# A change to a kernel

A Trainium2 kernel in raw Bass. Each change is traced through the code before it is run; then its result is given, and at the end why.

## The inputs

The reference program's inputs, by name, type and shape:

~~~text
x: float32 [12500, 256]
src: int32 [200000]
dst: int32 [200000]
L0_gnn_eps: float32 [1]
L0_gnn_W1: float32 [256, 512]
L0_gnn_b1: float32 [512]
L0_gnn_W2: float32 [512, 256]
L0_gnn_b2: float32 [256]
L0_gnn_gamma: float32 [256]
L0_gnn_beta: float32 [256]
L0_ffn_gate_w: float32 [256, 8]
L0_ffn_gate_b: float32 [8]
L0_ffn_w1: float32 [8, 256, 1024]
L0_ffn_b1: float32 [8, 1024]
L0_ffn_w2: float32 [8, 1024, 256]
L0_ffn_b2: float32 [8, 256]
~~~

## The kernel

This version passes the check below. Parts that the changes do not touch are left out, as marked.

~~~python
from contextlib import ExitStack
from dataclasses import dataclass
import numpy as np
import concourse.bass as bass
from concourse import mybir
ALU = mybir.AluOpType
ACT = mybir.ActivationFunctionType
AX = mybir.AxisListType
RMAX = bass.bass_isa.ReduceOp.max
F32 = mybir.dt.float32
F16 = mybir.dt.float16
I32 = mybir.dt.int32
P = 128
N = 12500
D = 256
NE = 200000
NX = 8
F = 1024
CAP = -(-5 * N // (4 * NX))
DK = D // P
H1 = 2 * D
H1C = H1 // P
FC = F // P
QT = 4
QN = QT * P
NQ = -(-N // QN)
NB = NQ * QT
ET = -(-NE // P)
EFULL = NE // P
# ... lines 30 to 36 stand in the diff
FIRST = tuple(sum(sum(tiles) for tiles in UNIT_TILES[:u]) for u in range(NU + 1))
HT = FIRST[NU]
PHASES = []
GROUP_OF = []
_tile = _group = 0
for _end, _g in GROUPS:
    PHASES.append((_tile, _end - _tile, _g, _group))
    GROUP_OF += [_group + i // _g for i in range(_end - _tile)]
    _group += (_end - _tile) // _g
    _tile = _end
HG = _group
SINGLE = 40 * RG
NG = -(-(ET - HT) // GT)
NIT = -(-NG // RG)
EP = HT + NG * GT
PT = 4
NP = EP // PT
PAD_DST = NB * P - QN + 255
HI = 98
KEY = HI * TW
OH = KEY + P
CW = P + 8
XK = 4
SLOTS = QN * -(-CAP // QN)
SG = SLOTS // QN
ROW = D + 12
R5 = 5
X_SCALE, W_SCALE, MID_SCALE = 2.0 ** 10, 2.0 ** 8, 2.0 ** 4
EPS = 1e-5
SKIP = float(1 << 24)
assert NQ % R5 == 0 and D == 2 * P and PAD_DST >= N
assert EP % PT == 0 and HT % PT == 0 and HI * P >= N and KEY <= 2 * D
MIX = 4
PIECES = 2
TILES, MIXED = {}, {}
_at, _tile = 0, 0
for _u, _all in enumerate(UNIT_TILES):
    for _n in _all:
        TILES[_at] = range(_tile, _tile + _n)
        _tile += _n
        _at += 1
    for _i in range(MIX):
# ... lines 79 to 91 stand in the diff
for _g in range(NG):
    if not BOUNDS or closed_before(_g) != BOUNDS[-1][2]:
        BOUNDS.append([_g, _g + 1, closed_before(_g)])
    BOUNDS[-1][1] = _g + 1
CONSTS = 6 + len(BOUNDS)
IDLE = NB - 2 + P * P
def walk(engine, stages, count, ring):
    def step(s):
        for stage, lag in stages:
            if 0 <= s - lag < count:
                stage(s - lag, (s - lag) % ring, (s - lag) // ring)
    for s in range(ring):
        step(s)
    with engine.Fori(1, count // ring - 1) as it:
        for j in range(ring):
            for stage, lag in stages:
                stage(it * ring + j - lag, (j - lag) % ring, it if j >= lag else it - 1)
    for s in range(count - ring, count + max(lag for _, lag in stages)):
        step(s)
def wait_count(engine, sem, value, register, step=1):
    if isinstance(value, int):
        engine.wait_ge(sem, value)
    else:
        engine.wait_ge(sem, register)
        engine.reg_add(register, register, step)
def counter(engine, name, start):
    register = engine.alloc_register(name)
    engine.reg_mov(register, start)
    return register
def at(q, n=1):
    return bass.ds(q * n, n)
def kernel_program(nc, x, src, dst, src_tail, dst_tail, eps, W1, b1, W2, b2, gamma, beta, gate_w, gate_b,
                   w1, xb1, w2, xb2, out):
    table = nc.dram_tensor("table", (P, NB, 2 * D), F16, kind="Internal").ap()
    rows_of = nc.dram_tensor("rows_of", (P, EP), I32, kind="Internal").ap()
    targets = nc.dram_tensor("targets", (P, EP), I32, kind="Internal").ap()
    buf = nc.dram_tensor("slot_rows", (NX * SLOTS, ROW), F32, kind="Internal").ap()
    with ExitStack() as whole:
        def keep(name, shape, dt):
            return whole.enter_context(nc.sbuf_tensor(name, shape, dt))
        ident = keep("ident", [P, P], F32)
        epsc = keep("epsc", [P, 1], F32)
        w1f = keep("w1f", [P, DK, F], F32)
        w2f = keep("w2f", [P, FC, D], F32)
        b1f = keep("b1f", [P, FC], F32)
        with ExitStack() as gnn:
            def hold(name, shape, dt):
                return gnn.enter_context(nc.sbuf_tensor(name, shape, dt))
            nodes = hold("nodes", [P, NQ, QT * D], F32)
            stats = hold("stats", [P, DK, NQ * 6], F32)
            gam = hold("gam", [P, DK], F32)
            bet = hold("bet", [P, DK], F32)
            with ExitStack() as edges:
                def lend(name, shape, dt):
                    return edges.enter_context(nc.sbuf_tensor(name, shape, dt))
                plan = Plan(
                    cold=lend("cold", [P, NG * GT], F32), key=lend("key", [P, HT], F32), low=lend("low", [P, HT], F32),
                    words=lend("words", [P, NG], I32), cols=lend("cols", [P, HG], I32),
                    unit=lend("unit", [P, NU], I32), least=lend("least", [P, NG], F32),
                    above=lend("above", [P, NG], F32), below=lend("below", [P, NG], F32),
                    upper=lend("upper", [P, NU], F32), lower=lend("lower", [P, NU], F32),
                    general=lend("general", [P, 1], I32), base=lend("base", [P, NB], F32),
                    iota=lend("iota", [P, KEY], F16), ring=lend("ring", [P, 2 * P], F16),
                    selfs=lend("selfs", [P, 1], F32), counts=lend("counts", [P, HI, CW], F16))
                W1s = lend("W1s", [P, DK, H1], F32)
                W2s = lend("W2s", [P, H1C, D], F32)
                b1s = lend("b1s", [P, H1C], F32)
                b2s = lend("b2s", [P, DK], F32)
                stage_norm(nc, x, src, dst, src_tail, dst_tail, eps, W1, b1, W2, b2, gamma, beta, table, rows_of,
                           targets, ident, epsc, nodes, plan, w1f, w2f, W1s, W2s, b1s, b2s, gam, bet)
                stage_edges(nc, table, rows_of, targets, buf, ident, nodes, plan, stats, w1f, w2f, W1, W2, W1s, W2s, b1s,
                            b2s)
            stage_route(nc, x, gate_w, gate_b, buf, out, ident, epsc, nodes, stats, gam, bet, w1, xb1, w2,
                        w1f, w2f, b1f)
        stage_experts(nc, buf, w1, xb1, w2, xb2, out, ident, w1f, w2f, b1f)
@dataclass
class Plan:
    cold: object
    key: object
    low: object
# ... lines 172 to 187 left out
def stage_norm(nc, x, src, dst, src_tail, dst_tail, eps, W1, b1, W2, b2, gamma, beta, table, rows_of, targets,
               ident, epsc, nodes, plan, w1f, w2f, W1s, W2s, b1s, b2s, gam, bet):
    with ExitStack() as ctx:
# ... lines 191 to 221 left out
        WRONGS = (HT - 1, HG, HT - 16, NG, NU, 1, SINGLE)
# ... lines 223 to 238 left out
        with nc.Block() as block_:
            @block_.sync
            def _(sp):
                def load(q, j, rnd):
                    if not (isinstance(rnd, int) and rnd == 0):
                        sp.wait_ge(s_xn, q - R5 + 1)
                    if isinstance(q, int) and q == NQ - 1:
                        sp.dma_start(xin[:, j, 0, :], x[q * QN:q * QN + P, :]).then_inc(s_x[j], 16)
                        sp.dma_start(xin[0:N - q * QN - P, j, 1, :], x[q * QN + P:N, :]).then_inc(s_x[j], 16)
                    else:
                        sp.dma_start(xin[:, j, :, :],
                                     x[at(q, QN), :].rearrange("(t p) d -> p t d", p=P)).then_inc(s_x[j], 16)
# ... lines 251 to 263 left out
                for it in range(1, NQ // R5 - 1):
                    for j in range(R5):
                        store(it * R5 + j - R5, j, it - 1)
                        load(it * R5 + j, j, it)
# ... lines 268 to 271 left out
                for q in range(NQ - R5, NQ):
                    store(q - R5, q % R5, q // R5 - 1)
                    load(q, q % R5, q // R5)
                for q in range(NQ - R5, NQ):
                    store(q, q % R5, q // R5)
                for j in range(R5):
                    sp.wait_ge(s_tab[j], 16 * (NQ // R5))
                sp.wait_ge(s_kept, 32)
            @block_.gpsimd
            def _(pool):
# ... lines 282 to 305 left out
            def _(act):
# ... lines 307 to 326 left out
                walk(act, [(std, 0), (parts, 1)], NQ, R5)
                act.wait_ge(s_w, 64)
            @block_.vector
            def _(dve):
# ... lines 331 to 342 left out
                def stat(q, j, rnd):
                    if isinstance(q, int) and q == NQ - 1:
# ... lines 345 to 390 left out
                def windows():
# ... lines 392 to 412 left out
                    also(nc.vector.scalar_tensor_tensor(out=wrong[6], in0=block8[:, 1, 0:SINGLE], scalar=-float(P - 4),
                                                        in1=block8[:, 0, 0:SINGLE], op0=ALU.add, op1=ALU.add))
# ... lines 415 to 470 left out
                def ranges(q, j, rnd):
# ... lines 472 to 477 left out
                    if q == NQ - R5:
                        windows()
                    if q == NQ - R5 + 1:
                        words()
                    if q == NQ - R5 + 2:
                        columns()
                walk(dve, [(stat, 0), (norm, 1), (low, 2), (ranges, 0)], NQ, R5)
                dve.wait_ge(s_rng, link[0])
def stage_edges(nc, table, rows_of, targets, buf, ident, nodes, plan, stats, w1f, w2f, W1, W2, W1s, W2s, b1s,
                b2s):
    with ExitStack() as ctx:
# ... lines 489 to 495 left out
        BANKS = 4
        LAST = P * -(-(N - (NQ - 1) * QN) // P)
# ... lines 498 to 500 left out
        OWN = NQ // 2
# ... lines 502 to 508 left out
        hT = sb("e_hT", [P, DK, QN], F32)
        hrow = hT[:, :, :].rearrange("p k (t d) -> p (k t) d", d=D)
        mid = sb("e_mid", [P, H1C, QN], F32)
# ... lines 512 to 518 left out
        up = psum("e_up", [P, 2, QN], F32)
# ... lines 520 to 524 left out
        s_hot, s_rel, s_sum, s_add, s_flush = sem("e_hot_s"), sem("e_rel_s"), sem("e_sum"), sem("e_add"), sem("e_flush")
        s_hrow, s_turn, s_hT, s_up, s_mid, s_down, s_h2 = (
            sem("e_hrow_s"), sem("e_turn"), sem("e_hT_s"), sem("e_up_s"), sem("e_mid_s"), sem("e_down_s"),
# ... lines 528 to 535 left out
        def block_no(number):
            return at(nc.s_assert_within(number, 0, NB - 1, skip_runtime_bounds_check_because="stage_norm makes it"))
        def group_no(number):
            return at(nc.s_assert_within(number, 0, NG - 1, skip_runtime_bounds_check_because="an iteration's group"))
# ... lines 540 to 545 left out
        def quads_at(n, r):
            return [q for q in ORDER[:-1] if AT[q] == (n, r)]
# ... lines 548 to 562 left out
        with nc.Block() as block:
            @block.sync
            def _(sp):
# ... lines 566 to 596 left out
            def _(pool):
# ... lines 598 to 620 left out
                with pool.Fori(0, SINGLE // RG):
# ... lines 622 to 627 left out
                with pool.Fori(0, NG // RG - SINGLE // RG - 1):
# ... lines 629 to 634 left out
                for r in range(NG % RG):
                    pool.wait_ge(s_idx[r], 16 * (NG // RG) + 16)
                    pool.wait_ge(s_free, NG - NG % RG + r + 1 - RG - SINGLE)
                    gather(r)
            @block.tensor
            def _(pe):
                turn = counter(pe, "turn", 1)
# ... lines 642 to 644 left out
                with pe.If(general_rounds(pe) > 0):
                    with pe.Fori(0, general_rounds(pe)) as g:
                        first, end_ = block_range(pe, pe.value_load(ranges_of[0:1, at(g)], min_val=0, max_val=1 << 14))
                        pe.wait_ge(s_pgot, g * (16 * PT) + 16 * PT)
                        with pe.Fori(first, end_):
                            pe.wait_ge(s_phot, turn)
                            pe.wait_ge(s_padd, turn)
                            pe.reg_add(turn, turn, 1)
# ... lines 653 to 658 left out
                        pe.wait_ge(s_psum, pe.snap(pe.snap(turn) - 1))
                        pe.sem_inc(s_pfree, 1)
                    pe.reg_mov(turn, 1)
# ... lines 662 to 664 left out
                def gathered_once(number):
# ... lines 666 to 668 left out
                    pe.wait_ge(s_add, number + 1)
# ... lines 670 to 675 left out
                def gathered(n, r):
# ... lines 677 to 680 left out
                    with pe.Fori(0, left):
                        place = pe.snap(turn) % 2
                        pe.wait_ge(s_hot, turn)
                        pe.wait_ge(s_add, turn)
                        pe.reg_add(turn, turn, 1)
# ... lines 686 to 691 left out
                    pe.wait_ge(s_sum, turn)
                    pe.sem_inc(s_free, 1)
                def count(t):
                    group = GROUP_OF[t]
                    pe.wait_ge(s_tall, t + 1)
                    nc.tensor.matmul(tally[:, group % BANKS, 0:KEY], tall[:, t % OR, KEY:OH], tall[:, t % OR, 0:KEY],
                                     start=(t == GROUP_OF.index(group)), stop=(group not in GROUP_OF[t + 1:])
# ... lines 699 to 708 left out
                def quad(q, width=QN):
                    k = ORDER.index(q)
                    if k > 0:
                        pe.wait_ge(s_h2, k * DK)
                    pe.wait_ge(s_hrow, k + 1)
                    for c in range(DK):
                        for t in range(QT):
                            ins = nc.tensor.transpose(up[:, c, t * P:(t + 1) * P],
                                                      hrow[:, t, c * P:(c + 1) * P], ident[:, :])
                    ins.then_inc(s_turn, 1)
                    pe.wait_ge(s_hT, k + 1)
                    for c in range(H1C):
                        if c >= 2:
                            pe.wait_ge(s_mid, k * H1C + (c - 1))
                        for j in range(DK):
                            ins = nc.tensor.matmul(up[:, c % 2, 0:width], W1s[:, j, c * P:(c + 1) * P],
                                                   hT[:, j, 0:width], start=(j == 0), stop=(j == DK - 1))
                        ins.then_inc(s_up, 1)
                    pe.wait_ge(s_mid, k * H1C + H1C)
                    for c in range(DK):
                        for j in range(H1C):
                            ins = nc.tensor.matmul(up[:, c, 0:width], W2s[:, j, c * P:(c + 1) * P], mid[:, j, 0:width],
                                                   start=(j == 0), stop=(j == H1C - 1))
                    ins.then_inc(s_down, 1)
                pe.reg_mov(turn, SINGLE + 1)
                pe.wait_ge(s_w, 32)
                for n in range(NIT):
                    for r in range(RG):
                        for t in tiles_at(n, r):
                            count(t)
                        if n * RG + r < SINGLE:
# ... lines 740 to 744 left out
                        for q in quads_at(n, r):
                            quad(q)
                quad(NQ - 1, LAST)
            @block.scalar
            def _(act):
# ... lines 750 to 763 left out
                def quad(q, width=QN):
                    k = ORDER.index(q)
                    act.wait_ge(s_turn, k + 1)
                    nc.scalar.activation(hT[:, :, 0:width], up[:, :, 0:width], ACT.Identity).then_inc(s_hT, 1)
                    for c in range(H1C):
                        act.wait_ge(s_up, k * H1C + (c + 1))
                        nc.scalar.activation(mid[:, c, 0:width], up[:, c % 2, 0:width], ACT.Relu,
                                             bias=b1s[:, c:c + 1]).then_inc(s_mid, 1)
                    act.wait_ge(s_down, k + 1)
                    for c in range(DK):
                        nc.scalar.activation(nodes[:, q, c * QN:c * QN + width], up[:, c, 0:width], ACT.Identity,
                                             bias=b2s[:, c:c + 1]).then_inc(s_h2, 1)
                blank(0)
                for n in range(NIT):
                    if n in SPREAD and SPREAD[n] + 1 < NU:
                        blank(SPREAD[n] + 1)
                    for r in range(RG):
                        for q in quads_at(n, r):
                            quad(q)
                quad(NQ - 1, LAST)
            @block.vector
            def _(dve):
                turn = counter(dve, "turn", 1)
# ... lines 787 to 789 left out
                for q in range(OWN, NQ):
# ... lines 791 to 793 left out
                dve.wait_ge(s_own2, NQ - OWN)
                def one_hot(rows, number, place, tiles, s_made):
                    nc.vector.tensor_scalar(rel[:, place, 0:tiles], rows, plan.base[:, block_no(number)], None,
                                            ALU.subtract).then_inc(s_made, 1)
                    dve.wait_ge(s_made, turn)
# ... lines 799 to 807 left out
                with dve.If(general_rounds(dve) > 0):
                    with dve.Fori(0, general_rounds(dve)) as g:
# ... lines 810 to 813 left out
                        with dve.Fori(first, end_) as number:
                            one_hot(somef[:, :], dve.snap(number), 0, PT, s_prel).then_inc(s_phot, 1)
                            dve.wait_ge(s_psum, turn)
                            dve.wait_ge(s_padd, turn)
                            add_sums(0, dve.snap(number)).then_inc(s_padd, 1)
                            dve.reg_add(turn, turn, 1)
                    dve.wait_ge(s_padd, turn)
                    nc.vector.memset(sums[:, 0, 0:D], 0.0).then_inc(s_cleared, 1)
                    dve.wait_ge(s_cleared, 1)
                    dve.reg_mov(turn, 1)
                dve.sem_inc(s_sum, 1)
                dve.sem_inc(s_add, 1)
                dve.reg_mov(turn, SINGLE + 1)
                last_group = counter(dve, "last_group", SINGLE - 1)
                flushed = [0]
                def add_window(place, group):
                    for b, mask in ((0, plan.above), (1, plan.below)):
                        row = blocks_of[:, block_no(dve.snap(dve.snap(last) + b)), :].rearrange("p a d -> p (a d)")
                        ins = nc.vector.scalar_tensor_tensor(
                            out=row, in0=sums[:, place, 0:D], scalar=mask[:, group], in1=row,
                            op0=ALU.mult, op1=ALU.add)
                    return ins
                def gathered_once(number):
                    place = (number + 1) % 2
                    nc.vector.tensor_scalar(rel[:, place, :], plan.cold[:, number * GT:(number + 1) * GT],
                                            plan.least[:, at(number)], None, ALU.subtract).then_inc(s_rel, 1)
                    word = dve.value_load(plan.words[0:1, at(number)], min_val=0, max_val=1 << 21)
                    shift = dve.snap(dve.snap(word // P) % P)
                    dve.wait_ge(s_rel, number + 1)
                    for t in range(GT):
                        ins = nc.vector.tensor_scalar(hot[:, place, t, :], plan.ring[:, ring_at(shift)],
                                                      rel[:, place, t:t + 1], None, ALU.is_equal)
                    ins.then_inc(s_hot, 1)
                    dve.wait_ge(s_sum, number + 1)
                    dve.wait_ge(s_add, number + 1)
                    add_window(1 - place, at(max(number - 1, 0))).then_inc(s_add, 1)
                    dve.reg_mov(last, dve.snap(word % P))
                def gathered(n, r):
                    word = dve.value_load(plan.words[0:1, at(n * RG + r)], min_val=0, max_val=1 << 21)
                    block, windows = dve.snap(word % P), dve.snap(word // (P * P))
                    shift = dve.snap(dve.snap(word // P) % P)
                    group = dve.snap(n * RG + r) if not isinstance(n, int) else n * RG + r
                    with dve.Fori(0, windows) as window:
                        place = dve.snap(dve.snap(turn) % 2)
                        nc.vector.tensor_scalar(rel[:, place, :], plan.cold[:, at(n * RG + r, GT)],
                                                plan.least[:, at(n * RG + r)], plan.base[:, block_no(dve.snap(window))],
                                                ALU.subtract, ALU.subtract).then_inc(s_rel, 1)
                        dve.wait_ge(s_rel, turn)
                        for t in range(GT):
                            ins = nc.vector.tensor_scalar(hot[:, place, t, :], plan.ring[:, ring_at(shift)],
                                                          rel[:, place, t:t + 1], None, ALU.is_equal)
                        ins.then_inc(s_hot, 1)
                        dve.wait_ge(s_sum, turn)
                        dve.wait_ge(s_add, turn)
                        add_window(dve.snap(1 - place), group_no(dve.snap(last_group))).then_inc(s_add, 1)
                        dve.reg_mov(last, dve.snap(block + window))
                        dve.reg_mov(last_group, group)
                        dve.reg_add(turn, turn, 1)
                def then(ins):
                    flushed[0] += 1
                    ins.then_inc(s_spread, 1)
                    dve.wait_ge(s_spread, flushed[0])
                def one_hots(t):
                    dve.wait_ge(s_tile, t + 1)
                    nc.vector.tensor_scalar(tall[:, t % OR, 0:KEY], plan.iota[:, :], plan.key[:, t:t + 1], None,
                                            ALU.is_equal)
                    nc.vector.tensor_scalar(tall[:, t % OR, KEY:OH], plan.iota[:, 0:P], plan.low[:, t:t + 1], None,
                                            ALU.is_equal).then_inc(s_tall, 1)
                def count(group):
                    last_tile = len(GROUP_OF) - 1 - GROUP_OF[::-1].index(group)
                    column = dve.value_load(plan.cols[0:1, group:group + 1], min_val=0, max_val=P - 1)
                    dve.wait_ge(s_tile, OR + last_tile + 1)
                    if group > 0:
                        dve.wait_ge(s_count, group)
                    place = counts[:, :, bass.ds(column, TW)]
                    nc.vector.tensor_tensor(place, place, tally[:, group % BANKS, 0:KEY].rearrange("p (k d) -> p k d", d=TW),
                                            ALU.add).then_inc(s_count, 1)
                def counted(t):
                    one_hots(t)
                    unit = max(u for u in range(NU) if FIRST[u] <= t)
                    if t == FIRST[unit] or GROUP_OF[t - 1] != GROUP_OF[t]:
                        group = GROUP_OF[t] - (BANKS - 1)
                        if group == GROUP_OF[FIRST[unit]]:
                            dve.wait_ge(s_blank, (unit + 1) * COUNT_ZEROS)
                        if group >= GROUP_OF[FIRST[unit]]:
                            count(group)
                def fold(u):
                    for group in range(GROUP_OF[FIRST[u + 1] - 1] - (BANKS - 2), GROUP_OF[FIRST[u + 1] - 1] + 1):
                        count(group)
                    dve.wait_ge(s_count, GROUP_OF[FIRST[u + 1] - 1] + 1)
                    wide = counts[:, :, 0:CW - P]
                    nc.vector.tensor_tensor(wide, wide, counts[:, :, P:CW], ALU.add).then_inc(s_fold, 1)
                def spread(u, turns):
                    first = dve.snap(dve.value_load(plan.unit[0:1, u:u + 1], min_val=0, max_val=N) // P)
                    dve.wait_ge(s_used, (u + 1) * (MIX * RG * PIECES + 1) + 2)
                    dve.wait_ge(s_add, turns)
                    for half in range(2):
                        for b, mask in ((0, plan.upper), (1, plan.lower)):
                            row = blocks_of[:, block_no(dve.snap(first + b)), :].rearrange("p a d -> p (a d)")
                            ins = nc.vector.scalar_tensor_tensor(
                                out=row, in0=tally[:, BANKS - 1, half * D:(half + 1) * D], scalar=mask[:, u:u + 1], in1=row,
                                op0=ALU.mult, op1=ALU.add)
                            then(ins)
                def measure(q, width=QN):
                    dve.wait_ge(s_h2, ORDER.index(q) * DK + DK)
                    for c in range(DK):
                        nc.vector.bn_stats(stats[:, c, q * 6:q * 6 + 6], nodes[:, q, c * QN:c * QN + width])
                def quad(q):
                    k = ORDER.index(q)
                    if k > 0:
                        measure(ORDER[k - 1])
                    nc.vector.tensor_scalar(hrow.rearrange("p t d -> p (t d)"), nodes[:, q, :], 1.0, None,
                                            ALU.mult).then_inc(s_hrow, 1)
                for n in range(NIT):
                    if n in MIXED and MIXED[n][1] == 0:
                        fold(MIXED[n][0])
                    for r in range(RG):
                        for t in tiles_at(n, r):
                            counted(t)
                        if n * RG + r < SINGLE:
                            gathered_once(n * RG + r)
                        elif n * RG + r < NG:
                            gathered(n, r)
                        if n in SPREAD and r == 0:
                            spread(SPREAD[n], n * RG + 2 if n * RG < SINGLE else turn)
                        for q in quads_at(n, r):
                            quad(q)
                dve.wait_ge(s_sum, turn)
                dve.wait_ge(s_add, turn)
                then(add_window(dve.snap(dve.snap(dve.snap(turn) + 1) % 2), group_no(dve.snap(last_group))))
                quad(NQ - 1)
                measure(NQ - 1, N - (NQ - 1) * QN)
def load_expert(sp, nc, w1, xb1, w2, w1f, w2f, b1f, e, signal):
    sp.dma_start(w1f[:, :, :], w1[at(e), :, :].rearrange("a (k p) f -> p (a k) f", p=P)).then_inc(signal, 16)
    sp.dma_start(w2f[:, :, :], w2[at(e), :, :].rearrange("a (k p) d -> p (a k) d", p=P)).then_inc(signal, 16)
    with nc.allow_non_contiguous_dma(reason="small vector"):
        sp.dma_start(b1f[:, :], xb1[at(e), :].rearrange("a (c p) -> p (a c)", p=P)).then_inc(signal, 16)
def stage_route(nc, x, gate_w, gate_b, buf, out, ident, epsc, nodes, stats, gam, bet, w1, xb1, w2, w1f, w2f, b1f):
    with ExitStack() as ctx:
        def sb(name, shape, dt):
            return ctx.enter_context(nc.sbuf_tensor(name, shape, dt))
        def psum(name, shape, dt):
            return ctx.enter_context(nc.psum_tensor(name, shape, dt))
        def sem(name):
            return ctx.enter_context(nc.semaphore(name))
        bnv = sb("r_bnv", [P, DK, 2], F32)
        bns = sb("r_bns", [P, DK], F32)
        bnr = sb("r_bnr", [P, DK], F32)
        scale = sb("r_scale", [P, DK], F32)
        ms = sb("r_ms", [P, DK], F32)
        shift = sb("r_shift", [P, DK], F32)
        gw = sb("r_gw", [P, DK, NX], F32)
        gb = sb("r_gb", [P, NX], F32)
        gwh = sb("r_gwh", [P, DK, NX], F16)
        gwl = sb("r_gwl", [P, DK, NX], F16)
        ones = sb("r_ones", [P, P], F16)
        tri = sb("r_tri", [P, P], F16)
        rev = sb("r_rev", [P, NX], F32)
        node1 = sb("r_node1", [P, NB], F32)
        xin = sb("r_xin", [P, R5, QT, D], F32)
        row = sb("r_row", [P, R5, QT, ROW], F32)
        hbn = sb("r_hbn", [P, DK, QN], F32)
        xn = sb("r_xn", [P, QT, D], F32)
        xTh = sb("r_xTh", [P, DK, QN], F16)
        xTl = sb("r_xTl", [P, DK, QN], F16)
        st = sb("r_st", [P, R5, QT, 6], F32)
        mv = sb("r_mv", [P, R5, QT, 2], F32)
        sd = sb("r_sd", [P, R5, QT], F32)
        lg = sb("r_lg", [P, QT, NX], F32)
        mx = sb("r_mx", [P, QT], F32)
        cand = sb("r_cand", [P, QT, NX], F32)
        best = sb("r_best", [P, QT], F32)
        hot = sb("r_hot", [P, QT, NX], F16)
        more = sb("r_more", [P, NX], F32)
        seen = sb("r_seen", [P, R5, NX], F16)
        mine = sb("r_mine", [P, QT, NX], F32)
        pos = sb("r_pos", [P, QT], F32)
        slot = sb("r_slot", [P, QT], F32)
        over = sb("r_over", [P, QT], F32)
        slot2 = sb("r_slot2", [P, QT], F32)
        pad = sb("r_pad", [P, NB], F32)
        offset = sb("r_offset", [P, NB], F32)
        slots = sb("r_slots", [P, R5, QT], I32)
        turned = psum("r_turned", [P, QT, D], F32)
        back = psum("r_back", [P, DK, QN], F32)
        logit = psum("r_logit", [P, QT, NX], F32)
        count = psum("r_count", [P, QT, NX], F32)
        s_gw, s_const, s_tri, s_rows, s_bn = sem("r_gw_s"), sem("r_const"), sem("r_tri_s"), sem("r_rows"), sem("r_bn")
        s_bnsd, s_gwh, s_gwl, s_xlo, s_ones, s_offset = (
            sem("r_bnsd"), sem("r_gwh_s"), sem("r_gwl_s"), sem("r_xlo"), sem("r_ones_s"), sem("r_offset_s"))
        s_w = sem("r_w")
        s_x = [sem(f"r_x{j}") for j in range(R5)]
        s_out = [sem(f"r_out{j}") for j in range(R5)]
        s_scat = [sem(f"r_scat{j}") for j in range(R5)]
        s_hbn, s_turn, s_x2, s_var, s_std, s_rstd, s_xn, s_back, s_xT, s_logit = (
            sem("r_hbn_s"), sem("r_turn"), sem("r_x2_s"), sem("r_var"), sem("r_std"), sem("r_rstd"), sem("r_xn_s"),
            sem("r_back_s"), sem("r_xT_s"), sem("r_logit_s"))
        s_stat, s_hotv, s_hot, s_count, s_slotv, s_slot, s_node = (
            sem("r_stat"), sem("r_hotv"), sem("r_hot_s"), sem("r_count_s"), sem("r_slotv"), sem("r_slot_s"),
            sem("r_node_s"))
        with nc.Block() as block:
            @block.sync
            def _(sp):
                sp.dma_start(gw[:, :, :], gate_w.rearrange("(k p) e -> p k e", p=P)).then_inc(s_gw, 16)
                sp.dma_start(gb[:, :], gate_b.unsqueeze(0).broadcast_to((P, NX))).then_inc(s_gw, 16)
                def load(q, j, rnd):
                    if not (isinstance(rnd, int) and rnd == 0):
                        sp.wait_ge(s_x2, q - R5 + 1)
                    if isinstance(q, int) and q == NQ - 1:
                        sp.dma_start(xin[:, j, 0, :], x[q * QN:q * QN + P, :]).then_inc(s_x[j], 16)
                        sp.dma_start(xin[0:N - q * QN - P, j, 1, :], x[q * QN + P:N, :]).then_inc(s_x[j], 16)
                    else:
                        sp.dma_start(xin[:, j, :, :],
                                     x[at(q, QN), :].rearrange("(t p) d -> p t d", p=P)).then_inc(s_x[j], 16)
                def store(q, j, rnd):
                    sp.wait_ge(s_x2, q + 1)
                    if isinstance(q, int) and q == NQ - 1:
                        sp.dma_start(out[q * QN:q * QN + P, :], row[:, j, 0, 0:D]).then_inc(s_out[j], 16)
                        sp.dma_start(out[q * QN + P:N, :], row[0:N - q * QN - P, j, 1, 0:D]).then_inc(s_out[j], 16)
                    else:
                        sp.dma_start(out[at(q, QN), :].rearrange("(t p) d -> p t d", p=P),
                                     row[:, j, :, 0:D]).then_inc(s_out[j], 16)
                walk(sp, [(load, 0), (store, 3)], NQ, R5)
                load_expert(sp, nc, w1, xb1, w2, w1f, w2f, b1f, 0, s_w)
                sp.wait_ge(s_w, 48)
                for j in range(R5):
                    sp.wait_ge(s_out[j], 16 * (NQ // R5) + (16 if j == (NQ - 1) % R5 else 0))
            @block.gpsimd
            def _(pool):
# ... lines 1043 to 1060 left out
                for q in range(NQ):
                    scatter(q, q % R5)
                for j in range(R5):
                    pool.wait_ge(s_scat[j], 16 * QT * (NQ // R5))
            @block.tensor
            def _(pe):
                def turn(q, j, rnd):
# ... lines 1068 to 1108 left out
                walk(pe, [(turn, 1), (counts, 4), (gate, 3), (turn_back, 2)], NQ, R5)
            @block.scalar
            def _(act):
# ... lines 1112 to 1116 left out
                def norm(q, j, rnd):
                    if not (isinstance(q, int) and q == 0):
                        act.wait_ge(s_turn, q)
                    for k in range(DK):
                        ins = nc.scalar.activation(
                            hbn[:, k, :], nodes[:, at(q), k * QN:(k + 1) * QN].rearrange("p a b -> p (a b)"),
# ... lines 1123 to 1140 left out
                walk(act, [(columns, 3), (rows, 2), (norm, 0), (std, 1)], NQ, R5)
            @block.vector
            def _(dve):
# ... lines 1144 to 1167 left out
                def add(q, j, rnd):
                    dve.wait_ge(s_turn, q + 1)
                    if isinstance(q, int) and q == NQ - 1:
# ... lines 1171 to 1274 left out
                walk(dve, [(low_columns, 3), (add, 1), (route, 3), (norm, 1)], NQ, R5)
                last_slots(NQ - 1, (NQ - 1) % R5)
def stage_experts(nc, buf, w1, xb1, w2, xb2, out, ident, w1f, w2f, b1f):
    with ExitStack() as ctx:
# ... lines 1279 to 1297 left out
        xTh = sb("x_xTh", [P, 2, DK, QN], F16)
        xTl = sb("x_xTl", [P, 2, DK, QN], F16)
        midf = sb("x_midf", [P, MB, QN], F32)
        midh = sb("x_midh", [P, 2, FC, QN], F16)
        midl = sb("x_midl", [P, 2, FC, QN], F16)
# ... lines 1303 to 1317 left out
        turned = psum("x_turned", [P, DK, QN], F32)
        up = psum("x_up", [P, MB, QN], F32)
# ... lines 1320 to 1350 left out
        with nc.Block() as block:
            @block.sync
            def _(sp):
# ... lines 1354 to 1367 left out
                def load(s, j, rnd):
                    if not (isinstance(s, int) and s < RW):
                        sp.wait_ge(s_res, s - RW + 1)
                    sp.dma_start(row[:, j, :, :],
                                 buf[at(s, QN), :].rearrange("(t p) d -> p t d", p=P)).then_inc(s_row[j], 16)
# ... lines 1373 to 1378 left out
            def _(pool):
# ... lines 1380 to 1408 left out
            def _(pe):
# ... lines 1410 to 1412 left out
                def turn(s, j, rnd):
# ... lines 1414 to 1460 left out
                walk(pe, [(take, 0), (turn, 0), (product_up, 1), (product_down, 2)], NS, R8)
            @block.scalar
            def _(act):
# ... lines 1464 to 1511 left out
            def _(dve):
# ... lines 1513 to 1597 left out
def kernel(x, src, dst, L0_gnn_eps, L0_gnn_W1, L0_gnn_b1, L0_gnn_W2, L0_gnn_b2, L0_gnn_gamma, L0_gnn_beta,
# ... lines 1599 to 1614 left out
    for name, a in arrays.items():
# ... lines 1616 to 1621 left out
~~~

## The check

Each version is built for the chip and then run in the instruction-level simulator with its race detector on. The run must end, and the outputs must be finite and agree with the reference within bounds. A version can fail by a data race, a semaphore race, a deadlock, NaN or inf, wrong values, a read of memory that it has not written, or a refusal by the build. The simulator fills memory that was never written with NaN and refuses most reads of bytes that still belong to an earlier tile. The race detector takes semaphore waits and drains, with what follows from them, as order. Queue order serves between TensorE's matmuls and transposes, except in the row-tile case below; on another engine it does not order a compute instruction's write after an earlier compute instruction's read, whatever the distance. It also counts as data races, when nothing orders them, two engines on one PSUM bank and 32-partition quadrant, reads included; two matmuls from different row tiles of one tiling mode into one bank and quadrant; and two Pool instructions in which different Q7 cores both read or both write the same 16 partitions, the cores being counted from each operand's start partition. A wait on an engine's compute instruction covers its earlier compute instructions. Most reads of SBUF or PSUM bytes last written under another tensor's name are refused, padding included.

## Change 1, to the kernel above

~~~diff
--- before.py
+++ after.py
@@ -30,7 +30,7 @@
 ETAIL = NE - EFULL * P
 GT = 8
 RG = 3
-UNIT_TILES = ((24, 24, 24, 24, 16, 16, 16), (8,) * 8, (8,) * 6, (8,) * 5, (8,) * 4)
+UNIT_TILES = ((24, 24, 24, 24, 16, 16, 16), (14, 14, 12, 12, 12), (12,) * 4, (10,) * 4, (11, 11, 10))
 GROUPS = ((96, 4), (168, 2), (328, 1))
 NU = len(UNIT_TILES)
 TW = 5
@@ -79,13 +79,13 @@
         MIXED[_at + _i] = (_u, _i)
     _at += MIX
 SPREAD = {n + 1: u for n, (u, i) in MIXED.items() if i == MIX - 1}
-AT = {2: (10, 2), 3: (14, 2), 4: (17, 2), 5: (19, 2), 6: (22, 2), 7: (24, 2), 8: (27, 2), 9: (29, 2), 10: (31, 2),
-      11: (33, 2), 12: (35, 2), 13: (36, 2), 14: (38, 2), 15: (40, 2), 16: (41, 2), 17: (43, 2), 18: (45, 2),
-      19: (46, 2), 20: (48, 2), 21: (49, 2), 0: (50, 0), 22: (50, 2), 1: (51, 0), 23: (51, 2)}
+AT = {2: (9, 2), 3: (13, 1), 4: (16, 1), 5: (19, 1), 6: (21, 2), 7: (24, 0), 8: (26, 1), 9: (28, 2), 10: (30, 2),
+      11: (32, 2), 12: (34, 1), 13: (36, 0), 14: (38, 0), 15: (39, 2), 16: (41, 0), 17: (42, 2), 0: (43, 1),
+      18: (44, 1), 19: (45, 2), 1: (46, 1), 20: (47, 0), 21: (48, 1), 22: (49, 2), 23: (51, 0)}
 ORDER = sorted(AT, key=lambda q: AT[q]) + [NQ - 1]
 assert sorted(ORDER) == list(range(NQ)) and PIECES * RG * MIX * XK == HI - HI % XK
 def closed_before(group):
-    return max([0] + [QN * (q + 1) for q, (it, _) in AT.items() if it <= group // RG])
+    return max([0] + [QN * (q + 1) for q, (it, r) in AT.items() if it * RG + r <= group])
 assert _at <= NIT and _tile == HT and max(SPREAD) <= min(AT[0], AT[1])[0]
 HOT_END = QN * 2
 BOUNDS = []
~~~

### Trace

1. The diff, hunk by hunk.
 - `UNIT_TILES`: units 1 to 4 are re-cut from 8 tiles an iteration to (14,14,12,12,12), (12)*4, (10)*4, (11,11,10). This moves `TILES`, `MIXED` and `SPREAD`, and so the use of `tall`, the `tally` banks, `s_tall`, `s_count` and `s_used`.
 - `AT`: block quads move to earlier (iteration, r). This touches `nodes`, `hrow`, `up` and the `s_hrow`..`s_h2` chain.
 - `closed_before`: a quad now closes from group `it * RG + r`. This touches `BOUNDS` and `CONSTS`.

2. Totals. The sums are 144, 64, 48, 40, 32, so HT = 328 and FIRST = 0, 144, 208, 256, 296, 328, all as before. GROUPS is unchanged, so HG = 24+36+160 = 220. NG = ceil(1235/8) = 155 and NIT = 52. Iterations: 23 counting plus 20 mixing, so `_at` = 43 <= 52.

3. Schedule. Unit 0 counts in 0..6 and mixes in 7..10; unit 1 in 11..15 and 16..19; unit 2 in 20..23 and 24..27; unit 3 in 28..31 and 32..35; unit 4 in 36..38 and 39..42. SPREAD keys are 11, 20, 28, 36, 43. The assert `max(SPREAD) <= min(AT[0], AT[1])[0]` reads 43 <= 43 and holds. Spread 43 runs at r = 0, quad 0 at (43,1): correct order.

4. Does `closed_before` admit a late add? `gathered_once(k)` adds the window of group k-1. A quad at (it,r) follows `gathered_once(it*3+r)`, so group it*3+r is added after it, and must be closed. The test `it * RG + r <= group` closes exactly that group. AT has 24 distinct keys 0..23, and `ORDER` appends 24; the sorted assert holds.

5. Do quads stay paired? PE, ACT and DVE all use `quads_at` with the same `ORDER`, and only indices k appear in the waits. For (9,2) as first and (51,0) as last, k runs 0..23, then 24. Closed.

6. Counting banks. PE's `count(t)` waits only `pe.wait_ge(s_tall, t + 1)` before the matmul into `tally[:, group % BANKS, 0:KEY]`, BANKS = 4. Bank reuse rests on DVE: `counted` adds group g-3 when g begins, hence group g-4 was read before `one_hots` of g. That covers counting against counting.

7. Does it cover `spread`? It reads `tally[:, BANKS - 1, ...]`, bank 3, the mixed result. DVE's order in iteration n is tiles of (n,0), `gathered_once`, then `spread`. So tiles of (n,0) must stay out of bank 3.

8. Trip n = 11: first tile 144, group 24+48/2 = 48, bank 0. Fourteen tiles over three r give at most five at r = 0: tiles 144..148, groups 48, 49, 50, banks 0 to 2. Clear.

9. Trip n = 20: first tile 208, group 60+40 = 100, bank 0, with one tile per group. Twelve tiles over three r give four at r = 0 under an even split (the body of `tiles_at` is left out): tiles 208..211, groups 100..103. Group 103 % 4 = 3. Before the change eight tiles gave at most three: groups 100..102, banks 0 to 2.

10. Does any wait hold `count(211)` behind the spread? `one_hots(211)` increments `s_tall` to 212 before DVE reaches `spread(1, 62)`. PE may then issue the start=True matmul into bank 3. `spread` waits `s_used` >= 2*25+2 = 52 and `s_add` >= 62. The latter is reached by DVE's own `gathered_once(60)`, which waited `s_sum` >= 61, fed by work through group 59 and the initial increment. That group precedes tile 211 on PE. Neither printed wait follows the tile 211 matmul. The lines that raise `s_used` are left out; its count matches mixing pieces.

11. So a TensorE write and VectorE reads of one bank and the same columns are unordered. The Trainium skill's PSUM page says such a pair on one bank and quadrant raises a collision and is not arbitrated. The mixed sums could also be overwritten.

12. Trips 28 and 36: first groups 148 and 188, both bank 0. Ten and eleven tiles give three or four at r = 0, so the same conflict depends on the rounding. Trip 43 has no tiles.

13. `counted(211)` also adds group 100, waiting `s_blank`. ACT issues `blank(2)` at the start of n = 20, and no printed line makes it wait on spread, so no cycle appears.

14. Forecast: the bank 3 conflict at iteration 20 comes first and stands on every schedule by the missing wait; overwritten sums would be its consequence. A data race is expected.

Verdict before the run: it fails with a data race (chance of passing: 7 in 100).

### Result

The version failed with a data race.

~~~text
RaceCondition: Single-core race (core 0)
READ(nodes) without proper synchronization with prior op WRITE(nodes) which is DVE instruction #2946, but this READ is only synchronized with DVE instructions through #2937.
Prior Instruction I-26230 : DVE TensorScalarPtr out=[dt.float32@nodes_set:R[DVE_tmp_26228][[25600, 128], [1, 256]]] in=[dt.float32@e_sums_set:R[DVE_tmp_26239][[1024, 128], [1, 256]], dt.float32@above_set:R[DVE_tmp_26243][[155, 128], [1, 1]], dt.float32@nodes_set:R[DVE_tmp_26228][[25600, 128], [1, 256]]] op0=AluOpType.mult reverse0=False op1=AluOpType.add reverse1=False apply_transpose=False is_tensor_scalar_addr=False is_scalar_tensor_tensor=True is_tensor_tensor_scan=False negate_second_output=False 
Current Instruction I-26272 : DVE TensorScalarPtr out=[dt.float32@e_hT_set:[[1024, 128], [1, 1024]]] in=[dt.float32@nodes_set+21504:[[25600, 128], [1, 1024]], 1] op0=AluOpType.mult reverse0=False op1=AluOpType.bypass reverse1=False apply_transpose=False is_tensor_scalar_addr=False is_scalar_tensor_tensor=False is_tensor_tensor_scan=False negate_second_output=False  update:S[e_hrow_s]++1
~~~

## Trying a fix

The message names two VectorE instructions. The read at `nodes_set+21504`, with 1024 columns a quad, is the `hrow` copy of quad 21, placed at (48, 1). The write, #2946, carries `above_set`, so it is the first half of an `add_window`. In the last window of `gathered(48, 1)` the `rel` subtraction fits #2937, the eight `hot` comparisons #2938 to #2945, and the add #2946; `wait_ge(s_rel, turn)` is the last cover. That add belongs to group 144. The new `closed_before` closes quad 21 only from group 145, and r = 1 in `AT` puts the copy straight behind the add. `wait_ge(s_add, turn)` stood before it, so it covers only earlier adds. A repair must wait for the newest add before each copy. `gathered_once` leaves the same gap. The wait belongs in the quad loop, where both counts are known; restoring `closed_before` would still fail a quad at r = 0.

~~~diff
--- before.py
+++ after.py
@@ -938,4 +938,5 @@
                             spread(SPREAD[n], n * RG + 2 if n * RG < SINGLE else turn)
                         for q in quads_at(n, r):
+                            dve.wait_ge(s_add, n * RG + r + 2 if n * RG + r < SINGLE else turn)
                             quad(q)
                 dve.wait_ge(s_sum, turn)
~~~

After `gathered_once(k)` the count of `s_add` is k + 2, the initial one included; after `gathered` it equals the advanced `turn`. The new wait therefore covers every add issued so far and asks for nothing later, so it cannot deadlock. Later groups stay outside the closed quad. The remaining risk is a fault at iterations 49 to 51 or in later stages. The bank 3 conflict feared at iteration 20 was not reported before iteration 48, which makes it unlikely. Chance of passing: 84 in 100.

The patched version passed the check.

The patched version, not run on a chip, passed, which confirms the missing wait. The patch cures the fault and keeps the whole change. By the code, a wait after `measure`, before the `hrow` copy, would serve too. "Must wait for the newest add" is too strict: the wait need only cover the last add that can still touch the quad. Closing the quad one group earlier, from `it * RG + r - 1`, would by the printed code let the existing `s_add` wait cover that add; this was not run. That #2946 belongs to group 144 supposes that group 145 has one window, which the message does not print. "r = 1 in `AT`" is not at fault: at every r the copy follows the newest add, with `bn_stats` between in all but the first quad. Restoring `closed_before` was not run: "would still fail" is unproven.

## Why change 1 failed

The race detector's rule decides: VectorE's own order does not cover a read after a write. Before the change, quads 2 to 23 ran at r = 2 and closed from group it * RG, so the `s_add` waits at r = 1 and 2 covered the last open add. The Trainium skill's VectorE page calls such a read unsafe, but one intervening op sufficed there; here several intervene, so harm on a chip is unclear.

The trace in hindsight. The outcome was forecast from a wrong cause, a conflict in `tally` bank 3 at iteration 20. Step 14's "stands on every schedule" is false: the run went on to (48, 1), and the patched version keeps the same counting schedule and passes. Step 11's "unordered" and step 12's "same conflict" fall with it. Step 9's "even split" was a guess at the left-out `tiles_at`, and step 10 rested on the left-out lines that raise `s_used`; whichever of these keeps bank 3 safe is not printed. Step 4 had the right line in hand, `it * RG + r <= group`, but tested only the add after the quad. The add just before it, of group it * RG + r - 1, was not checked for a wait. The counts in steps 2 and 3 hold, and so do the first groups and their banks in steps 8 and 12; the tiles per r there rest on `tiles_at` too.

To carry over. When a change moves a read closer to in-place adds on the same VectorE queue, or narrows the rule for which groups are closed, find the last add before the read that can still touch its bytes and check that a completion wait covers it; do not check only the first add after the read.
